# A change to a kernel

A Trainium2 kernel in Tile. Each change is traced through the code before it is run; then its result is given, and at the end why.

## The inputs

The reference program's inputs, by name, type and shape:

~~~text
x: float32 [8, 256, 512]
ctx_2048: float32 [8, 256, 512]
L0_xattn_ssm_kernel: float32 [32, 512]
L0_xattn_D: float32 [32]
L0_ffn_w1: float32 [2048, 512]
L0_ffn_b1: float32 [2048]
L0_ffn_w2: float32 [512, 2048]
L0_ffn_b2: float32 [512]
L1_xattn_context_lens: int32 [1]
L1_xattn_Wq: float32 [512, 512]
L1_xattn_bq: float32 [512]
L1_xattn_gq: float32 [512]
L1_xattn_Wk: float32 [512, 512]
L1_xattn_bk: float32 [512]
L1_xattn_gk: float32 [512]
L1_xattn_Wv: float32 [512, 512]
L1_xattn_bv: float32 [512]
L1_xattn_Wk_img: float32 [512, 512]
L1_xattn_bk_img: float32 [512]
L1_xattn_gk_img: float32 [512]
L1_xattn_Wv_img: float32 [512, 512]
L1_xattn_bv_img: float32 [512]
L1_xattn_Wo: float32 [512, 512]
L1_xattn_bo: float32 [512]
L1_ffn_wa: float32 [512, 16]
L1_ffn_rg: float32 [16, 512, 256]
L1_ffn_rgb: float32 [16, 256]
L1_ffn_rw1: float32 [16, 512, 256]
L1_ffn_rb1: float32 [16, 256]
L1_ffn_rw2: float32 [16, 256, 512]
L1_ffn_rb2: float32 [16, 512]
L1_ffn_sg: float32 [2, 512, 256]
L1_ffn_sgb: float32 [2, 256]
L1_ffn_sw1: float32 [2, 512, 256]
L1_ffn_sb1: float32 [2, 256]
L1_ffn_sw2: float32 [2, 256, 512]
L1_ffn_sb2: float32 [2, 512]
~~~

## The kernel

This version passes the check below. Parts that the changes do not touch are left out, as marked.

~~~python
from contextlib import ExitStack, contextmanager
import concourse.bass as bass
import concourse.tile as tile
from concourse import mybir
from concourse.masks import make_identity
from concourse._compat import with_exitstack
F32 = mybir.dt.float32
BF16 = mybir.dt.bfloat16
AF = mybir.ActivationFunctionType
ALU = mybir.AluOpType
AX = mybir.AxisListType
PSUM = bass.MemoryType.PSUM
DRAM = bass.MemoryType.DRAM
P = 128
B, S, D = 8, 256, 512
DC = D // P
NT = B * S
H, HD = 32, 8
EXT = 12
PAIRS = 36
YSTEP = 64
FF = 2048
# ... lines 23 to 32 left out
LN_EPS = 1e-5
# ... lines 34 to 37 left out
def view(t, offset, dims):
    return bass.AP(tensor=t.tensor, offset=t.offset + offset, ap=[list(t.ap[0])] + dims)
# ... lines 40 to 42 left out
    first = len(block.bb.instructions)
# ... lines 44 to 58 left out
def tile_kernel(ctx: ExitStack, tc: tile.TileContext, a: dict, out: bass.AP):
    nc = tc.nc
    const = ctx.enter_context(tc.tile_pool(name="const", bufs=1))
    stat = ctx.enter_context(tc.tile_pool(name="stat", bufs=6))
# ... lines 63 to 73 left out
    ln_eps, ln_eps2 = column(LN_EPS, "ln_eps"), column(LN_EPS * LN_EPS, "ln_eps2")
# ... lines 75 to 82 left out
    xs = const.tile([P, 2, B, D], F32, name="xs")
    xv = a["x"].rearrange("(b h p) d -> p h b d", p=P, h=2)
    def load_rows(h):
        for b in range(B):
            nc.sync.dma_start(xs[:, h, b, :], xv[:, h, b, :])
# ... lines 88 to 116 left out
    def moments(tiles, name):
        mv = stat.tile([P, len(tiles), 2], F32, tag="mv", name=f"{name}_mv")
        for i, t in enumerate(tiles):
            moment(mv[:, i, :], t, f"{name}{i}")
        return mv
    def transposed(pool, src, name, tag, chunks=range(DC)):
        ps = pool.tile([P, DC, P], F32, tag=tag, name=name)
        for at, c in enumerate(chunks):
# ... lines 125 to 131 left out
    psA = tc.tile_pool(name="psA", bufs=2, space=PSUM)
    pp = psA.__enter__()
    class Ternary:
# ... lines 135 to 140 left out
        def load(self, i):
            raw = fp.tile([P, FF], F32, tag="big", bufs=4, name=f"{self.name}_raw{i}")
            k = self.wT.shape[0] // self.n
            nc.scalar.dma_start(
                raw.rearrange("p (j f) -> p j f", f=self.wT.shape[1]),
                self.wT[i * k : (i + 1) * k, :].rearrange("(j p) f -> p j f", p=P),
            )
            self.raws.append(raw)
# ... lines 149 to 157 left out
        def scales(self):
            name = self.name
            tot = pp.tile([P, 1], F32, tag="tr", name=f"{name}_tot")
# ... lines 161 to 202 left out
    def root(ve, name):
# ... lines 204 to 212 left out
    class Pair:
        def __init__(self, g):
            half, b0 = g // 4, 2 * (g % 4)
            self.nm, self.g = f"f{g}", g
            self.T = [xs[:, half, b0 + i, :] for i in range(2)]
        def moments(self):
            self.mv = moments(self.T, self.nm)
            self.factor()
        def factor(self):
            ve = stat.tile([P, 2], F32, tag="rs_ve", name=self.nm + "a_ve")
            affine(ve, self.mv[:, :, 1], 1.0 + LN_EPS, ln_eps2)
            self.r = root(ve, self.nm + "a")
        def rounded(self):
            nm, xc = self.nm, fp.tile([P, 2, D], F32, tag="xc", bufs=2, name=self.nm + "_xc")
            self.xc = xc
            for i in range(2):
                nc.vector.tensor_scalar(
                    xc[:, i, :], self.T[i], self.mv[:, i, 0:1], None, ALU.subtract
# ... lines 231 to 238 left out
        def gradually(self):
            nm = self.nm
            self.mv = stat.tile([P, 2, 2], F32, tag="mv", name=nm + "_mv")
            for i in range(2):
                moment(self.mv[:, i, :], self.T[i], f"{nm}{i}")
                yield
            nmean = stat.tile([P, 2], F32, tag="nmr", bufs=2, name=nm + "_nm")
            times(nmean, self.mv[:, :, 0], -1.0)
# ... lines 247 to 249 left out
            for i in range(2):
                nc.scalar.activation(
                    self.xc[:, i, :], self.T[i], AF.Identity, bias=nmean[:, i : i + 1]
# ... lines 253 to 286 left out
        def turn_x(self):
            nm = self.nm
            self.xq = []
            for i in range(2):
                ps = transposed(pp, self.xc[:, i, :], f"{nm}_xT{i}", "tr")
                xq = fp.tile([P, DC, P], BF16, tag="xq", bufs=2, name=f"{nm}_xq{i}")
                nc.scalar.activation(xq, ps, AF.Identity, bias=nmagic)
                self.xq.append(xq)
        def turn_u(self):
            nm = self.nm
            ps = pp.tile([P, 2, P], F32, tag="tr", name=nm + "_uT")
# ... lines 298 to 300 left out
            nc.scalar.copy(self.ub, ps)
            self.hs = []
            for i in range(2):
                k = (2 * self.g + i) % 6
                pool, bufs = (fp, 4) if k < 4 else (fm, 2)
                self.hs.append(pool.tile([P, FF], F32, tag="big", bufs=bufs, name=f"{nm}_h{i}"))
            self.hsum = stat.tile([P, 2, 2], F32, tag="hsum", name=nm + "_hsum")
        def hidden(self, i, half):
            hp = pp.tile([P, FF // 2], F32, tag="conv", name=f"{self.nm}_hp{i}{half}")
# ... lines 310 to 344 left out
        def scales(self):
            nm = self.nm
            ve = stat.tile([P, 2], F32, tag="rs_ve", name=nm + "h_ve")
            affine(ve, self.hss, 1.0 / FF, ln_eps)
            self.rh = root(ve, nm + "h")
        def rounded_back(self):
            nm = self.nm
            qh, ah, _ = quant_scales(self.hmax, self.rh, nm + "hq")
# ... lines 353 to 357 left out
                )
            self.hq = [None, None]
        def turn_back(self, i, f):
            if f == 0:
                self.hq[i] = fp.tile([P, FC, P], BF16, tag="hq", bufs=2, name=f"{self.nm}_hq{i}")
            ps = transposed(pp, self.hs[i][:, f * D : (f + 1) * D], f"{self.nm}_hT{i}{f}", "tr")
            nc.scalar.activation(
                self.hq[i][:, f * DC : (f + 1) * DC, :], ps, AF.Identity, bias=nmagic
            )
        def back(self, i):
            op = pp.tile([P, D], F32, tag="mm", bufs=2, name=f"{self.nm}_op{i}")
            for c in range(FC):
                nc.tensor.matmul(
                    op, lhsT=self.hq[i][:, c, :], rhs=w2q[:, c, :], start=(c == 0), stop=(c == FC - 1)
                )
            self.op = op
        def update(self, i):
            T = self.T[i]
            nc.vector.scalar_tensor_tensor(T, self.op, self.s2[:, i : i + 1], T, ALU.mult, ALU.add)
            nc.gpsimd.tensor_tensor(T, T, b2b, ALU.add)
    dpool = ctx.enter_context(tc.tile_pool(name="dram", bufs=1, space=DRAM))
    xd = dpool.tile([XROWS, D], F32, name="xd")
    yd = dpool.tile([XROWS + P, D], F32, name="yd")
    blank = const.tile([P, P], F32, name="blank")
    nc.gpsimd.memset(blank, 0.0)
    fill = lambda: nc.sync.dma_start(
        xd.rearrange("(p j) (c q) -> p (j c) q", p=P, q=P),
        blank.unsqueeze(1).to_broadcast([P, XROWS // P * DC, P]),
    )
    mix = tc.tile_pool(name="mix", bufs=2, side="right")
    mp = mix.__enter__()
    kp = fp.tile([H, 640], F32, tag="big", bufs=4, name="kp")
    nc.vector.memset(kp, 0.0)
    nc.scalar.dma_start(kp[:, P - 1 : P - 1 + D], a["ssm_kernel"])
    dcol = mp.tile([H, 1], F32, bufs=1, name="dcol")
    nc.scalar.dma_start(dcol, a["D"])
    G = 2
    A = DC * B
    kgs = fp.tile([P, 2, A, G * HD], F32, tag="xc", bufs=2, name="kgs")
    def load_group(g):
        kg = kgs[:, g % 2, :, :]
        queue = nc.sync if g else nc.scalar
        queue.dma_start(kg, a["ctxG"][g].rearrange("p (a n) -> p a n", n=G * HD))
        return kg
    kg0 = load_group(0)
    loads = in_order(tc, ("SP",))
    loads.__enter__()
    load_rows(0)
    nc.vector.tensor_tensor(kp[:, P - 1 : P], kp[:, P - 1 : P], dcol, ALU.add)
    kpd = dpool.tile([H, 640], F32, name="kpd")
    nc.scalar.dma_start(kpd, kp)
    nc.scalar.activation(stat.tile([P, 1], F32, tag="first", bufs=1, name="first"), zero, AF.Sqrt, bias=zero)
    qT = mp.tile([P, DC, NT], F32, bufs=1, name="qT")
    xns = fp.tile([P, 2, D], F32, tag="xc", bufs=2, name="xns")
    PERM = [0, 3, 1, 2]
    def turned(xn, nm, t0):
        ps = transposed(pp, xn, nm, "tr", PERM)
        return lambda copy: copy(qT[:, :, t0 : t0 + P], ps)
    def minus_mean(mv, r, n, name):
        nmr = stat.tile([P, n], F32, tag="nmr", bufs=2, name=name)
        nc.vector.scalar_tensor_tensor(nmr, mv[:, :, 0], -1.0, r, ALU.mult, ALU.mult)
        return nmr
    def first_norm():
        by_act, by_dve = (
            fp.tile([P, 4, D], F32, tag="big", bufs=4, name=f"xn0_{q}") for q in range(2)
        )
        mv = stat.tile([P, B, 2], F32, tag="mv0", bufs=1, name="ln0_mv")
        for b in range(B):
# ... lines 426 to 450 stand in the diff
            moment(mv[:, b, :], xs[:, 1, b, :], f"ln1_{b}")
            if b < B - 1:
                yield
        rest = rsqrt(mv[:, :, 1], ln_eps, B, "ln1")
        yield
        r = rest()
        nmr = minus_mean(mv, r, B, "ln1_nmr")
        for b in range(0, B + 2, 2):
            if b:
                for i in (b - 2, b - 1):
                    turned(xns[:, i % 2, :], f"q1_{i}", i * S + P)(nc.scalar.copy)
            if b < B:
                for i in (b, b + 1):
                    nc.scalar.activation(
                        xns[:, i % 2, :], xs[:, 1, i, :], AF.Identity,
                        bias=nmr[:, i : i + 1], scale=r[:, i : i + 1],
                    )
            yield
    def mixed(half):
        for b in range(B):
            t0 = b * S + half * P
            ps = pp.tile([P, D], F32, tag="tr", name=f"mix{b}_{half}")
            for c in range(DC):
                nc.tensor.transpose(
                    ps[:, c * P : (c + 1) * P], qT[:, PERM.index(c), t0 : t0 + P], ident
                )
            nc.vector.tensor_tensor(xs[:, half, b, :], xs[:, half, b, :], ps, ALU.add)
            yield
    qTv = qT.rearrange("p c (b n) -> p (c b) n", n=S)
    def wrap(dst, src, second=nc.scalar.copy):
        src = src.rearrange("p a (h i) -> p a h i", i=HD)
        nc.scalar.copy(dst[:, :, :, 0:HD], src)
        second(dst[:, :, :, HD:EXT], src[:, :, :, 0 : EXT - HD])
    late = []
    for n in range(2):
        t = mp.tile([P, A, 3, 11], F32, bufs=1, name=f"late{n}")
        nc.gpsimd.memset(t, 0.0)
        late.append(t)
    def pairs_of(g, kg):
        kx = mp.tile([P, DC * B, G, EXT], F32, tag="kx", name=f"kx{g}")
        wrap(kx, kg)
        kv = mp.tile([P, A * G, PAIRS], F32, tag="kv", name=f"kv{g}")
        nc.gpsimd.tensor_tensor(
            view(kv, 0, [[PAIRS, A * G], [HD, 4], [1, HD]]),
            view(kx, 0, [[EXT, A * G], [0, 4], [1, HD]]),
            view(kx, 0, [[EXT, A * G], [1, 4], [1, HD]]),
            ALU.mult,
        )
        nc.gpsimd.tensor_tensor(
            kv[:, :, 32:36],
            view(kx, 0, [[EXT, A * G], [1, 4]]),
            view(kx, 4, [[EXT, A * G], [1, 4]]),
            ALU.mult,
        )
        return kv
    def rows_of(g, second=nc.scalar.copy):
        qx = mp.tile([P, DC * B, G, EXT], F32, tag="qx", name=f"qx{g}")
        wrap(qx, qTv[:, :, g * G * HD : (g + 1) * G * HD], second)
        return qx
    def group(g):
        return pairs_of(g, load_group(g) if g > 1 else kg1), rows_of(g)
    def sums(h, wl, wh, c1):
        nc.vector.tensor_tensor(wh, wl[:, :, 0:2, :], wh, ALU.add)
        nc.vector.tensor_tensor(wl[:, :, 2, :], wl[:, :, 2, :], wh[:, :, 0, :], ALU.add)
        nc.vector.tensor_tensor(wh[:, :, 1, :], wl[:, :, 2, :], wh[:, :, 1, :], ALU.add)
    def finish(h, wl, wh, c1):
        nc.vector.tensor_tensor(
            qTv[:, :, h * HD : (h + 1) * HD], wh[:, :, 1, :], c1[:, :, 0:HD], ALU.add
        )
    tps = []
    def load_filter():
        h = len(tps)
        if h < H:
            tps.append(mp.tile([P, D], F32, tag="tp", bufs=3, name=f"tp{h}"))
            row = kpd[h : h + 1, :]
# ... lines 526 to 553 stand in the diff
                view(wc, l2 * A2 * 33 + 1, [[33, A2], [12, 3], [1, HD]]),
                view(y, HD, [[YSTEP, A2], [HD, 3], [1, HD]]),
                view(qx, q0, [[G * EXT, A2], [0, 3], [1, HD]]),
                ALU.mult,
            )
            for d, w in ((0, wl[:, at, 0:2, :]), (2, wh[:, at, :, :])):
                nc.vector.tensor_tensor(
                    w,
                    view(y, d * HD, [[YSTEP, A2], [HD, 2], [1, HD]]),
                    view(qx, q0 + d, [[G * EXT, A2], [1, 2], [1, HD]]),
                    ALU.mult,
                )
            nc.vector.tensor_tensor(
                view(wl, l2 * A2 * 24 + 16, [[24, A2], [4, 2], [1, 4]]),
                view(y, 32, [[YSTEP, A2], [0, 2], [1, 4]]),
                view(qx, q0 + 4, [[G * EXT, A2], [4, 2], [1, 4]]),
                ALU.mult,
            )
            if l2 == 0:
                between()
        if unfinished:
            finish(*unfinished)
        c1 = mp.tile([P, A, 11], F32, bufs=1, tag="c1", name=f"c1_{h}")
        nc.gpsimd.tensor_tensor(c1, wc[:, :, 0, :], wc[:, :, 1, :], ALU.add)
        nc.gpsimd.tensor_tensor(c1, c1, wc[:, :, 2, :], ALU.add)
        nc.gpsimd.tensor_tensor(c1[:, :, 0:3], c1[:, :, 0:3], c1[:, :, 8:11], ALU.add)
        return h, wl, wh, c1
# ... lines 581 to 593 stand in the diff
    norm1, mixed0, bias_rows = second_norm(), mixed(0), bias_parts()
    ahead = [p.gradually() for p in pairs[:2]]
    def between():
        if unfinished:
            sums(*unfinished)
        if 1 <= h <= 13:
            next(norm1)
        elif 17 <= h <= 24:
            next(mixed0)
        elif h > 24:
            next(ahead[0], None)
        for _ in range((0, 1, 3)[max(h - H + 3, 0)]):
            next(ahead[1])
    for g in range(H // G):
        kv, qx = following
        for hh in range(G):
# ... lines 610 to 616 stand in the diff
                (w1t if g == 3 else w2t).total()
        if g in (1, 2):
            w1t.sum(2 * g - 2)
            w1t.sum(2 * g - 1)
        elif g == 3:
            w1t.scales()
        elif g == 5:
            tc.keep_in_program_order(nc.scalar.preload_act_table_set("gelu_and_others"))
        elif g in (6, 7, 8, 9):
            w1t.round(len(w2t.raws))
            w2t.load(len(w2t.raws))
        elif g == 11:
            w2t.scales()
        elif 11 < g < 15:
            w2t.round(g - 12)
            if g == 14:
                w2t.round(3)
        if g in (8, 9):
            w2t.sum(g - 8)
        elif g == 10:
            w2t.sum(2)
            w2t.sum(3)
            nc.scalar.dma_start(b2b, a["w2b"].partition_broadcast(P))
        if g in (9, 10, 12):
            next(bias_rows, None)
    sums(*unfinished)
    finish(*unfinished)
    mixed1 = mixed(1)
    NTT = 2 * B
    wa = const.tile([P, DC, 32], F32, name="wa")
    nc.gpsimd.memset(wa, 0.0)
    nc.sync.dma_start(wa[:, :, 0:E], a["wa"].rearrange("(c p) e -> p c e", p=P))
    gb = const.tile([P, SH + E, EC], F32, name="gb")
    nc.sync.dma_start(gb, a["gb"])
    eb1 = const.tile([P, SH + E, EC], F32, name="eb1")
    nc.sync.dma_start(eb1, a["eb1"])
    sel = const.tile([P, E], F32, name="sel")
    nc.gpsimd.tensor_tensor(sel, ident[:, 0:E], ident[:, 32 : 32 + E], ALU.add)
    nc.gpsimd.tensor_tensor(sel, sel, ident[:, 64 : 64 + E], ALU.add)
    nc.gpsimd.tensor_tensor(sel, sel, ident[:, 96 : 96 + E], ALU.add)
    dmv = const.tile([P, NTT, 2], F32, name="dmv")
    dr = const.tile([P, NTT], F32, name="dr")
    class Root:
        def __init__(self, v, k, eps, name):
            self.name = name
            self.ve = stat.tile([P, 2], F32, tag="rs_ve", name=f"{name}_ve")
            affine(self.ve, v, k, eps)
        def log(self):
            s = stat.tile([P, 2], F32, tag="rs_s", name=f"{self.name}_s")
            self.r0 = stat.tile([P, 2], F32, tag="rs_r0", name=f"{self.name}_r0")
            nc.scalar.activation(s, self.ve, AF.Ln, bias=zero)
            nc.scalar.activation(self.r0, s, AF.Exp, bias=zero, scale=-0.5)
        def newton(self):
            return newton(self.ve, self.r0, 2, self.name)
    def squares(pool, nm, i, pre, ss):
        junk = pool.tile([P, D], F32, tag="junk", name=f"{nm}_junk{i}")
        nc.scalar.activation(
            junk, pre[:, i, :], AF.Square, bias=zero, accum_out=ss[:, i : i + 1]
        )
    def head_major(pool, psum, nm, pre, gain):
        dst = pool.tile([P, DC, S], F32, tag=nm[:2], name=nm + "_T")
        for i in range(2):
            ps = transposed(psum, pre[:, i, :], f"{nm}_tr{i}", "tr")
            half = dst[:, :, i * P : (i + 1) * P]
            if gain is None:
                nc.scalar.copy(half, ps)
            else:
                nc.vector.tensor_tensor(
                    half, ps, gain.unsqueeze(2).to_broadcast([P, DC, P]), ALU.mult
                )
        return dst
    gqk = const.tile([P, DC], F32, name="gqk")
    def project(psum, nm, lT, w, i):
        t = psum.tile([P, D], F32, tag="mm", name=f"{nm}_mm{i}")
        for c in range(DC):
            nc.tensor.matmul(
                t, lhsT=lT[:, c, i * P : (i + 1) * P], rhs=w[:, c, :],
                start=(c == 0), stop=(c == DC - 1),
            )
        return t
    class Batch:
# ... lines 698 to 703 stand in the diff
            r = root.newton()
            for i in range(2):
                nc.vector.tensor_scalar(pre[:, i, :], pre[:, i, :], r[:, i : i + 1], None, ALU.mult)
# ... lines 707 to 723 stand in the diff
                    )
            if k in (2, 4):
                self.scaled(self.root, self.pre)
                self.done = self.pre
            if k in (0, 1):
# ... lines 729 to 737 stand in the diff
                if k == 2:
                    self.qpre, self.qss = self.columns("q")
                self.biased("q", self.xT, self.qpre, self.qss, k - 2)
            if k == 3:
                self.pre = self.qpre
            if k in (4, 5):
                if k == 4:
                    self.v = self.kpool.tile([P, 2, D], F32, tag="v", name=f"v{b}")
                nc.vector.tensor_tensor(
                    self.v[:, k - 4, :], project(self.psum, f"v{b}", self.cx, wsb["Wv"], k - 4), wsb["bv"], ALU.add
                )
        def biased(self, n, lT, pre, ss, i):
            nc.vector.tensor_tensor(
                pre[:, i, :], project(self.psum, f"{n}{self.b}", lT, wsb["W" + n], i), wsb["b" + n], ALU.add
            )
            self.to_square = (f"{n}{self.b}", i, pre, ss)
        def end(self, k):
            b = self.b
            self.turned(k)
            if k < 4:
                squares(self.kpool, *self.to_square)
            if k in (1, 3):
                ss = self.kss if k == 1 else self.qss
                self.root = Root(ss, 1.0 / D, rms_eps, f"{'kq'[k // 2]}{b}")
        def turned(self, k):
            b = self.b
            if k == 1:
                self.xT = self.qpool.tile([P, DC, S], F32, tag="xT", name=f"xT{b}")
                for i in range(2):
                    ps = transposed(self.psum, self.xn[i], f"xTp{b}{i}", "tr")
                    nc.scalar.copy(self.xT[:, :, i * P : (i + 1) * P], ps)
            if k == 3:
                self.kT = head_major(self.kpool, self.psum, f"kT{b}", self.done, None)
            if k == 5:
                self.qT = head_major(self.qpool, self.psum, f"qT{b}", self.done, gqk)
    def more_mixed():
        for _ in range(2):
            next(mixed1)
    one, two, three = pairs[:3]
    one.turn_x()
    one.turn_u()
    one.hidden(0, 0)
    for _ in ahead[1]:
        pass
    more_mixed()
    one.hidden(0, 1)
    more_mixed()
    one.hidden(1, 0)
    more_mixed()
    one.hidden(1, 1)
    more_mixed()
    mix.__exit__(None, None, None)
    aw = tc.tile_pool(name="aw", bufs=1, side="right")
    awp = aw.__enter__()
    wsb = {}
    for n in ("Wk", "Wv", "Wq", "Wo"):
        wsb[n] = awp.tile([P, DC, D], F32, name=f"{n}_sb")
        nc.sync.dma_start(wsb[n], a[n].rearrange("(c p) f -> p c f", p=P))
    for n in ("bk", "bv", "bq", "bo"):
        wsb[n] = awp.tile([P, D], F32, name=f"{n}_sb")
        nc.sync.dma_start(wsb[n], a[n].partition_broadcast(P))
    for n in ("gq", "gk"):
        wsb[n] = awp.tile([P, DC], F32, name=f"{n}_sb")
        nc.sync.dma_start(wsb[n], a[n])
    tc.keep_in_program_order(fill())
    tc.keep_in_program_order(
        nc.sync.dma_start(
            yd[NB * P + NO1 * Q :, :].rearrange("(p j) (c q) -> p (j c) q", p=P, q=P),
            blank.unsqueeze(1).to_broadcast([P, ((NO - NO1) * Q // P + 1) * DC, P]),
        )
    )
    first = tc.tile_pool(name="first", bufs=1, side="right")
    fk = first.__enter__()
    more = tc.tile_pool(name="more", bufs=2, side="right")
    fm = more.__enter__()
    two.turn_x()
    two.turn_u()
    one.centre()
    two.hidden(0, 0)
    three.moments()
    one.largest(0)
    two.hidden(0, 1)
    one.squares(0)
    three.rounded()
    two.hidden(1, 0)
    one.largest(1)
    one.squares(1)
    three.turn_x()
    one.scales()
    two.hidden(1, 1)
    three.turn_u()
    one.rounded_back()
    for g in range(2, 8 + 2):
        p = pairs[g] if g < 8 else None
        mid = pairs[g - 1] if g < 9 else None
        last = pairs[g - 2]
        left = pairs[g - 3] if g > 2 else None
        coming = pairs[g + 1] if g + 1 < 8 else None
        if g == 4:
            nc.vector.scalar_tensor_tensor(
                gqk, wsb["gq"], NHD**-0.5, wsb["gk"], ALU.mult, ALU.mult
# ... lines 839 to 844 stand in the diff
            )
        def turn_back(i, half):
# ... lines 847 to 854 stand in the diff
        if left:
            left.back(1)
        if mid:
            mid.centre()
            mid.largest(0)
        if left:
            left.update(1)
        if p and g > 2:
            p.turn_u()
        if mid:
            mid.squares(0)
        if p:
            p.hidden(0, 0)
        elif mid:
            mid.squares(1)
            more.__exit__(None, None, None)
            second = tc.tile_pool(name="second", bufs=1, side="right")
            batch.qpool = second.__enter__()
        turn_back(0, 0)
        if coming:
            coming.moments()
        if mid:
            mid.largest(1)
        prepare(0)
        if p:
            p.hidden(0, 1)
        turn_back(0, 1)
        if coming:
            coming.rounded()
        prepare(1)
        if p:
            p.hidden(1, 0)
        turn_back(1, 0)
        last.back(0)
        if mid and p:
            mid.squares(1)
        if mid:
            mid.scales()
        last.update(0)
        prepare(2)
        turn_back(1, 1)
        if p:
            p.hidden(1, 1)
        if mid:
            mid.rounded_back()
# ... lines 900 to 906 stand in the diff
    loads.__exit__(None, None, None)
    ffn.__exit__(None, None, None)
    psA.__exit__(None, None, None)
    with tc.tile_pool(name="att", bufs=2) as ap_, tc.tile_pool(
        name="psC", bufs=2, space=PSUM
    ) as pc:
        attention = in_order(tc)
        attention.__enter__()
        class Step:
            def __init__(self, batch, i, cp, p, oT):
                self.batch, self.b, self.i, self.cp, self.p, self.oT = batch, batch.b, i, cp, p, oT
                self.nm = f"{batch.b}{i}{cp}{p}"
            def scores(self, other):
                kT, qT = self.batch.kT, self.batch.qT
                self.sc, other.sc = (
                    pc.tile([P, 2, 2, S], F32, tag="sc", name=f"sc{s.nm}") for s in (self, other)
                )
                for cc in range(2):
                    for r in range(4):
                        rows = slice(r * NHD, (r + 1) * NHD)
                        c = 2 * self.cp + cc
                        nc.tensor.matmul(
                            (self, other)[r // 2].sc[:, r % 2, cc, :], lhsT=qT[rows, c, self.i * P : (self.i + 1) * P],
                            rhs=kT[rows, c, :], start=True, stop=True,
                        )
            def largest(self):
                self.mx = stat.tile([P, 4], F32, tag="mx", name=f"mx{self.nm}")
                nc.vector.tensor_reduce(
                    self.mx, self.sc.rearrange("p r c k -> p (r c) k"), AX.X, ALU.max, negate=True
                )
            def exps(self):
                self.pr = ap_.tile([P, 2, 2, S], F32, tag="pr", bufs=4, name=f"pr{self.nm}")
                self.den = stat.tile([P, 4], F32, tag="den", name=f"den{self.nm}")
                for h in range(4):
                    nc.scalar.activation(
                        self.pr[:, h // 2, h % 2, :], self.sc[:, h // 2, h % 2, :], AF.Exp,
                        bias=self.mx[:, h : h + 1], accum_out=self.den[:, h : h + 1],
                    )
            def normalise(self):
                rden = stat.tile([P, 4], F32, tag="rden", name=f"rden{self.nm}")
                nc.vector.reciprocal(rden, self.den)
                flat = self.pr.rearrange("p r c k -> p (r c) k")
                nc.gpsimd.tensor_tensor(
                    flat, flat, rden.unsqueeze(2).to_broadcast([P, 4, S]), ALU.mult
                )
            def turn(self):
                self.pts = []
                for rr in range(2):
                    pt = pc.tile([P, 2, 2, P], F32, tag="tr", name=f"pt{self.nm}{rr}")
                    for cc in range(2):
                        for k in range(2):
                            nc.tensor.transpose(
                                pt[:, cc, k, :], self.pr[:, rr, cc, k * P : (k + 1) * P], ident
                            )
                    pts = ap_.tile([P, 2, 2, P], F32, tag="pts", bufs=8, name=f"pts{self.nm}{rr}")
                    if rr:
                        nc.scalar.copy(pts, pt)
                    else:
                        nc.vector.tensor_copy(pts, pt)
                    self.pts.append(pts)
            def values(self, before):
                pts = before.pts + self.pts
                cp, v = self.cp, self.batch.v
                op = pc.tile([P, 2, P], F32, tag="mm", name=f"o{self.nm}")
                for cc in range(2):
                    for k in range(2):
                        for r in range(4):
                            d0 = (4 * (2 * cp + cc) + r) * NHD
                            nc.tensor.matmul(
                                op[r * NHD : (r + 1) * NHD, cc, :], lhsT=v[:, k, d0 : d0 + NHD],
                                rhs=pts[r][:, cc, k, :], start=(k == 0), stop=(k == 1),
                            )
                nc.scalar.copy(self.oT[:, 2 * cp : 2 * cp + 2, :], op)
        def project_out(b, i, oT):
            T = xs[:, i, b, :]
            fo = pc.tile([P, D], F32, tag="mm", name=f"fo{b}{i}")
            for c in range(DC):
                nc.tensor.matmul(
                    fo, lhsT=oT[:, c, :], rhs=wsb["Wo"][:, c, :], start=(c == 0), stop=(c == DC - 1)
                )
            nc.vector.tensor_tensor(T, T, fo, ALU.add)
            nc.gpsimd.tensor_tensor(T, T, wsb["bo"], ALU.add)
        class Norm:
            def __init__(self, b):
                self.at = slice(2 * b, 2 * b + 2)
                for i in range(2):
                    st = stat.tile([P, 6], F32, tag="bn", name=f"d{b}_bn{i}")
                    nc.vector.bn_stats(st, xs[:, i, b, :])
                    nc.vector.bn_aggr(dmv[:, 2 * b + i, :], st)
                self.root = Root(dmv[:, self.at, 1], 1.0, ln_eps, f"d{b}")
            def factor(self):
                nc.vector.tensor_copy(dr[:, self.at], self.root.newton())
        batches[1].kpool = batches[1].qpool = ap_
        batches[1].psum = pc
        steps = []
        for b in range(B):
            for i in range(2):
                oT = ap_.tile([P, DC, P], F32, tag="oT", name=f"oT_{b}{i}")
                steps += [(b, i, cp, p, oT) for cp in range(2) for p in range(2)]
        for n in range(len(steps) + 4):
            coming = None
# ... lines 1008 to 1014 stand in the diff
                if k < 6 and steps[n].b + 1 < B:
                    coming = batches[steps[n].b + 1]
            if 0 < n <= len(steps):
                steps[n - 1].normalise()
            if coming:
                coming.begin(k)
            if k == 7 and n > 8:
                finished.root.log()
            if n < len(steps) and n % 2:
                steps[n].exps()
            if n < len(steps) and n % 2 == 0:
                steps[n].scores(steps[n + 1])
                steps[n].largest()
            if 2 <= n < len(steps) + 2:
                steps[n - 2].turn()
            if n < len(steps) and n % 2 == 0:
                steps[n + 1].largest()
                steps[n].exps()
# ... lines 1033 to 1038 stand in the diff
                finished.factor()
            if 3 <= n < len(steps) + 3 and steps[n - 3].p:
                steps[n - 3].values(steps[n - 4])
            if n >= 4 and steps[n - 4].cp and steps[n - 4].p:
                project_out(steps[n - 4].b, steps[n - 4].i, steps[n - 4].oT)
        finished = Norm(B - 1)
        finished.root.log()
        finished.factor()
        attention.__exit__(None, None, None)
    second.__exit__(None, None, None)
    first.__exit__(None, None, None)
    aw.__exit__(None, None, None)
    mo = ctx.enter_context(tc.tile_pool(name="moe", bufs=1))
    experts = ctx.enter_context(tc.tile_pool(name="experts", bufs=3))
    pd = ctx.enter_context(tc.tile_pool(name="psD", bufs=4, space=PSUM))
    TB = 512
    def weights(names, e, name):
        src = [a[n][e] if isinstance(e, int) else a[n][bass.ds(e, 1)].rearrange("o d f -> (o d) f") for n in names]
        gu = experts.tile([P, DC, 2, EF], F32, tag="gu", bufs=5, name=f"{name}_gu")
        for k in range(2):
            nc.sync.dma_start(gu[:, :, k, :], src[k].rearrange("(c p) f -> p c f", p=P))
        w2 = experts.tile([P, EC, D], F32, tag="w2", bufs=4, name=f"{name}_w2")
        nc.sync.dma_start(w2, src[2].rearrange("(c p) f -> p c f", p=P))
        return gu, w2
    xTs = [
        experts.tile([P, DC, TB], F32, tag="gu", bufs=5, name=f"xT{tb}") for tb in range(2)
    ] + [mo.tile([P, DC, TB], F32, name=f"xT{tb}") for tb in (2, 3)]
    shared_names = ("sg", "sw1", "sw2")
    shw = [weights(shared_names, e, f"s{e}") for e in range(SH)]
    sb = experts.tile([P, SH, D], F32, tag="xr", bufs=2, name="sb")
    for e in range(SH):
        nc.sync.dma_start(sb[:, e, :], a["eb2"][E + e : E + e + 1].to_broadcast([P, D]))
    srow = mo.tile([P, D], F32, name="srow")
    base = mo.tile([P, E], F32, name="base")
    nc.gpsimd.iota(
        base, pattern=[[NS * P, E]], base=0, channel_multiplier=0,
        allow_small_or_imprecise_dtypes=True,
    )
    blockno = mo.tile([P, NO], F32, name="blockno")
    nc.gpsimd.iota(
        blockno, pattern=[[1, NO]], base=0, channel_multiplier=0,
        allow_small_or_imprecise_dtypes=True,
    )
    rev = mo.tile([P, E], F32, name="rev")
    for e in range(E):
        nc.gpsimd.memset(rev[:, e : e + 1], float(E - e))
    nc.gpsimd.tensor_tensor(srow, sb[:, 0, :], sb[:, 1, :], ALU.add)
    b1rows = dpool.tile([E, 2, EF], F32, name="b1rows")
    def bias_rows_out():
        for k, cols in enumerate((gb, eb1)):
            ps = pd.tile([E * EC, P], F32, tag="gh", name=f"b1T{k}")
            nc.tensor.transpose(ps, cols[:, SH:, :].rearrange("p e c -> p (e c)"), ident)
            rows = mo.tile([P, TB], F32, tag="ge", bufs=2, name=f"b1s{k}")[0 : E * EC, 0:P]
            nc.scalar.copy(rows, ps)
            nc.scalar.dma_start(b1rows[:, k, :].rearrange("e (c p) -> e c p", p=P), rows)
    stage = in_order(tc)
    stage.__enter__()
    tile_of = lambda t: xs[:, t % 2, t // 2, :]
    lg = pd.tile([P, NTT, E], F32, tag="po", name="lg")
    def normed(t, name):
        xn = mo.tile([P, D], F32, tag="xn", bufs=8, name=name)
        nc.vector.tensor_scalar(
            xn, tile_of(t), dmv[:, t, 0:1], dr[:, t : t + 1], ALU.subtract, ALU.mult
        )
        return xn
    def tiles_in(tb):
        for j in range(TB // P):
            t = tb * (TB // P) + j
            ps = transposed(pd, normed(t, f"dxn{t}"), f"dxT{t}", "gh")
            nc.scalar.copy(xTs[tb][:, :, j * P : (j + 1) * P], ps)
# ... lines 1109 to 1122 left out
    def gate_up(tb, e, f, w):
        gp = pd.tile([P, TB], F32, tag="gh", name=f"gp{e}_{tb}{f}")
# ... lines 1125 to 1129 left out
        up = pd.tile([P, TB], F32, tag="gh", name=f"up{e}_{tb}{f}")
# ... lines 1131 to 1136 left out
    def gated(tb, e, f, gu, yT):
        gp, up = gu
        ge = mo.tile([P, TB], F32, tag="ge", bufs=2, name=f"ge{e}_{tb}{f}")
# ... lines 1140 to 1161 left out
    slot = mo.tile([P, 2, NTT], mybir.dt.uint32, name="slot")
    over = mo.tile([P, 1], mybir.dt.int32, name="over")
    expert = mo.tile([P, NO], mybir.dt.int32, name="expert")
    def route():
# ... lines 1166 to 1172 left out
        for k in range(2):
# ... lines 1174 to 1183 left out
            hot.append(oh)
# ... lines 1185 to 1240 left out
        for t in range(NTT):
            xn = normed(t, f"dxs{t}")
            for k in range(2):
                ins = nc.gpsimd.indirect_dma_start(
                    out=xd, out_offset=offset(ap=slot[:, k, t : t + 1], axis=0),
                    in_=xn, in_offset=None,
# ... lines 1247 to 1249 left out
                scatters.append(ins)
# ... lines 1251 to 1264 left out
    class Unit:
# ... lines 1266 to 1275 left out
        def turn(self):
            self.xT = mo.tile([P, DC, NS * P], F32, tag="xTe", bufs=2, name=f"{self.name}_xT")
            for i in range(self.n // P):
                ps = transposed(pd, self.xr[:, i, :], f"{self.name}_xTp{i}", "gh")
                nc.scalar.copy(self.xT[:, :, i * P : (i + 1) * P], ps)
        def turn_back(self):
            pass
        def products(self):
            n = self.n
            self.y = mo.tile([P, EC, NS * P], F32, tag="y", bufs=2, name=f"{self.name}_y")
            for f in range(EC):
                gu = []
                for k in range(2):
# ... lines 1289 to 1294 left out
                    gu.append(ps)
# ... lines 1296 to 1313 left out
    class Double:
        def __init__(self, j):
# ... lines 1316 to 1321 left out
            for s in range(2):
                e = nc.sync.value_load(expert[0:1, 2 * j + s : 2 * j + s + 1], min_val=0, max_val=E - 1)
                self.w.append(weights(("rg", "rw1", "rw2"), e, f"{self.name}{s}"))
# ... lines 1325 to 1331 left out
        def turn(self):
            self.xT = mo.tile([P, DC, NS * P], F32, tag="xTe", bufs=2, name=f"{self.name}_xT")
            ps = transposed(pd, self.xr[:, 0, :], f"{self.name}_xTp", "gh")
            nc.scalar.copy(self.xT[:, :, 0:P], ps)
# ... lines 1336 to 1351 left out
        def turn_back(self):
# ... lines 1353 to 1355 left out
            nc.scalar.copy(self.y[:, :, 0:P], ps)
# ... lines 1357 to 1384 left out
    for (tb, e, f), n in zip(rest, (2, 2, 3, 3, 3, 3, 2)):
        gated(tb, e, f, gate_up(tb, e, f, shw[e]), yTs[tb])
        for _ in range(n):
# ... lines 1388 to 1394 left out
    for _ in pieces:
# ... lines 1396 to 1402 left out
    for i in range(len(order)):
        if i + 1 < len(order):
            units.append(order[i + 1]())
# ... lines 1406 to 1415 left out
    def gathered(t, rows, k):
        yg = mo.tile([P, D], F32, tag="xn", bufs=8, name=f"yg{t}{k}")
# ... lines 1418 to 1435 left out
    for tb in (2, 3):
        yT = hidden_rows(tb)
        for e in range(SH):
            for f in range(EC):
                gated(tb, e, f, gate_up(tb, e, f, shw[e]), yT)
                for _ in range(2 if tb + e + f > 2 else 0):
# ... lines 1442 to 1468 left out
def kernel(**inputs):
# ... lines 1470 to 1474 left out
    rev = ctx.T[::-1]
    ctx_g = rev.reshape(DC, P, B, H // 2, 16).transpose(3, 1, 0, 2, 4).reshape(H // 2, P, DC * B * 16)
    ctx_b = rev.reshape(DC, P, B, S).transpose(2, 1, 0, 3).reshape(B, P, DC * S)
    columns = lambda v: v.reshape(-1, P).T
    by_expert = lambda s, r: np.concatenate([s, r]).reshape(SH + E, EC, P).transpose(2, 0, 1)
    laid = {
# ... lines 1481 to 1485 left out
        "w1T": a["L0_ffn_w1"].T,
        "w1b": a["L0_ffn_b1"],
        "w2T": a["L0_ffn_w2"].T,
# ... lines 1489 to 1517 left out
    return r.results[0]["out"].reshape(B, S, D)
~~~

## The check

Each version is built for the chip and then run in the instruction-level simulator with its race detector on. The run must end, and the outputs must be finite and agree with the reference within bounds. A version can fail by a data race, a semaphore race, a deadlock, NaN or inf, wrong values, a read of memory that it has not written, or a refusal by the build. The simulator fills memory that was never written with NaN and refuses most reads of bytes that still belong to an earlier tile. Tile gives a tile its slot at its first write; tiles of one tag take their slots in the order in which the code first writes them, while other ready work may be reordered; a deadlock over slots is found when the kernel is built.

## Change 1, to the kernel above

~~~diff
--- before.py
+++ after.py
@@ -426,25 +426,20 @@
             moment(mv[:, b, :], xs[:, 0, b, :], f"ln0_{b}")
         r = rsqrt(mv[:, :, 1], ln_eps, B, "ln0")()
         nmr = minus_mean(mv, r, B, "ln0_nmr")
-        copies = []
+        first_products()
         for i in range(4):
             nc.scalar.activation(
                 by_act[:, i, :], xs[:, 0, i, :], AF.Identity, bias=nmr[:, i : i + 1],
                 scale=r[:, i : i + 1],
             )
-            copies.append((turned(by_act[:, i, :], f"q0_{i}", i * S), nc.scalar.copy))
             j = 4 + i
             nc.vector.tensor_scalar(
                 by_dve[:, i, :], xs[:, 0, j, :], mv[:, j, 0:1], r[:, j : j + 1],
                 ALU.subtract, ALU.mult,
             )
-            copies.append((turned(by_dve[:, i, :], f"q0_{j}", j * S), nc.vector.tensor_copy))
-            if i:
-                for _ in range(2):
-                    to_place, copy = copies.pop(0)
-                    to_place(copy)
-        for to_place, copy in copies:
-            to_place(copy)
+        for i in range(4):
+            turned(by_act[:, i, :], f"q0_{i}", i * S)(nc.scalar.copy)
+            turned(by_dve[:, i, :], f"q0_{4 + i}", (4 + i) * S)(nc.vector.tensor_copy)
     def second_norm():
         mv = stat.tile([P, B, 2], F32, tag="mv1", bufs=1, name="ln1_mv")
         for b in range(B):
@@ -526,28 +521,30 @@
             nc.sync.dma_start(
                 tps[h], bass.AP(tensor=row.tensor, offset=row.offset, ap=[[1, P], [1, D]])
             )
-    def head(h, kv, qx, between):
+    def product(h, kv, l2):
+        y = pp.tile([P, 2, B, YSTEP], F32, tag="conv", name=f"y{h}_{l2}")
+        for ll in range(2):
+            lc = PERM[2 * l2 + ll]
+            for mc in range(lc + 1):
+                dl = (lc - mc) * P
+                m0 = (DC - 1 - mc) * B
+                nc.tensor.matmul(
+                    y[:, ll, :, 0:PAIRS],
+                    lhsT=tps[h][:, dl : dl + P],
+                    rhs=view(kv, (m0 * G + h % G) * PAIRS, [[G * PAIRS, B], [1, PAIRS]]),
+                    start=(mc == 0),
+                    stop=(mc == lc),
+                )
+        return y
+    def head(h, kv, qx, between, made=()):
         hh = h % G
-        tp = tps[h]
         load_filter()
         wl = fp.tile([P, A, 3, HD], F32, tag="hq", bufs=2, name=f"wl{h}")
         wh = pp.tile([P, A, 2, HD], F32, tag="mm", name=f"wh{h}")
         wc = late[h % 2]
         A2 = 2 * B
         for l2 in range(DC // 2):
-            y = pp.tile([P, 2, B, YSTEP], F32, tag="conv", name=f"y{h}_{l2}")
-            for ll in range(2):
-                lc = PERM[2 * l2 + ll]
-                for mc in range(lc + 1):
-                    dl = (lc - mc) * P
-                    m0 = (DC - 1 - mc) * B
-                    nc.tensor.matmul(
-                        y[:, ll, :, 0:PAIRS],
-                        lhsT=tp[:, dl : dl + P],
-                        rhs=view(kv, (m0 * G + hh) * PAIRS, [[G * PAIRS, B], [1, PAIRS]]),
-                        start=(mc == 0),
-                        stop=(mc == lc),
-                    )
+            y = made[l2] if made else product(h, kv, l2)
             at = slice(l2 * A2, (l2 + 1) * A2)
             q0 = l2 * A2 * G * EXT + hh * EXT
             nc.vector.tensor_tensor(
@@ -581,13 +578,17 @@
     mixing = in_order(tc)
     mixing.__enter__()
     kv0 = pairs_of(0, kg0)
-    kg1 = load_group(1)
     load_filter()
     load_filter()
+    kg1 = load_group(1)
     load_rows(1)
     b1c = stat.tile([P, FC], F32, tag="b1c", bufs=1, name="b1c")
     nc.sync.dma_start(b1c, a["w1b"].rearrange("(p c) -> p c", p=P))
+    made = []
+    def first_products():
+        made.append(product(0, kv0, 0))
     first_norm()
+    made.append(product(0, kv0, 1))
     following = kv0, rows_of(0, nc.vector.tensor_copy)
     unfinished = None
     pairs = [Pair(g) for g in range(8)]
@@ -610,7 +611,7 @@
             h = g * G + hh
             if hh == 0 and g + 1 < H // G:
                 following = group(g + 1)
-            unfinished = head(h, kv, qx, between)
+            unfinished = head(h, kv, qx, between, () if h else made)
             if h < 4:
                 w1t.load(h)
             if hh == 0 and g in (3, 11):
@@ -698,6 +699,8 @@
         def __init__(self, b, pools, psum):
             self.b, self.psum = b, psum
             self.kpool, self.qpool = pools
+        def load(self):
+            b = self.b
             self.cx = (self.kpool or fk).tile([P, DC, S], F32, tag="cx", name=f"cx{b}")
             nc.sync.dma_start(self.cx, a["ctxB"][b].rearrange("p (c n) -> p c n", n=S))
         def scaled(self, root, pre):
@@ -707,17 +710,21 @@
         def columns(self, n):
             pre = (self.kpool if n == "k" else self.qpool).tile([P, 2, D], F32, tag="pre", name=f"{n}{self.b}_pre")
             return pre, stat.tile([P, 2], F32, tag="ss", name=f"{n}{self.b}_ss")
+        def moments(self):
+            b = self.b
+            self.mv = moments([xs[:, i, b, :] for i in range(2)], f"c{b}")
+            self.root = Root(self.mv[:, :, 1], 1.0, ln_eps, f"c{b}")
         def begin(self, k):
-            if k in (1, 2, 4):
+            if k in (0, 2, 4):
                 self.root.log()
         def middle(self, k):
             b = self.b
             T = [xs[:, i, b, :] for i in range(2)]
-            if k == 1:
+            if k == 0:
                 r = self.root.newton()
                 self.xn = []
                 for i in range(2):
-                    self.xn.append(self.qpool.tile([P, D], F32, tag="xn", name=f"cxn{b}{i}"))
+                    self.xn.append(self.qpool.tile([P, D], F32, tag="xn", bufs=2, name=f"cxn{b}{i}"))
                     nc.vector.tensor_scalar(
                         self.xn[i], T[i], self.mv[:, i, 0:1], r[:, i : i + 1],
                         ALU.subtract, ALU.mult,
@@ -729,9 +736,6 @@
                 if k == 0:
                     self.kpre, self.kss = self.columns("k")
                 self.biased("k", self.cx, self.kpre, self.kss, k)
-            if k == 0:
-                self.mv = moments(T, f"c{b}")
-                self.root = Root(self.mv[:, :, 1], 1.0, ln_eps, f"c{b}")
             if k == 1:
                 self.pre = self.kpre
             if k in (2, 3):
@@ -839,6 +843,8 @@
             )
         if g == 7:
             batch = Batch(0, (fk, None), pp)
+            batch.load()
+            following = Batch(1, (None, None), None)
         if g == 8:
             tc.keep_in_program_order(
                 nc.scalar.preload_act_table_set("natural_log_exp_and_others")
@@ -847,8 +853,12 @@
             for f in (2 * half, 2 * half + 1):
                 last.turn_back(i, f)
         def prepare(k):
+            if g == 9 and k == 2:
+                following.moments()
             if g == 8 or g == 9 and k < 2:
                 k += 4 * (g - 8)
+                if k == 0:
+                    batch.moments()
                 batch.begin(k)
                 batch.middle(k)
                 batch.end(k)
@@ -900,7 +910,8 @@
         prepare(3)
         if coming:
             coming.turn_x()
-    batches = [batch, Batch(1, (None, None), None)]
+    batches = [batch, following]
+    following.load()
     pairs[7].back(1)
     pairs[7].update(1)
     mixing.__exit__(None, None, None)
@@ -1008,7 +1019,7 @@
             k = n % 8
             if n < len(steps):
                 if k == 0 and 0 < steps[n][0] < B - 1:
-                    batches.append(Batch(steps[n][0] + 1, (ap_, ap_), pc))
+                    batches[-1].load()
                 if n % 2 == 0:
                     for j in (n, n + 1):
                         steps[j] = Step(batches[steps[j][0]], *steps[j][1:])
@@ -1033,6 +1044,9 @@
             if coming:
                 coming.middle(k)
                 coming.end(k)
+            if k == 7 and n + 9 < len(steps):
+                batches.append(Batch((n + 9) // 8, (ap_, ap_), pc))
+                batches[-1].moments()
             if k == 6 and n > 8:
                 finished = Norm((n - 14) // 8)
             elif k == 7 and n > 8:
~~~

### Trace

1. The diff in order.
 - `first_norm`: calls `first_products()` after `nmr`; all four activation/`tensor_scalar` pairs come first, then eight `turned` (tag "tr", `qT`).
 - `head`: matmuls move to `product(h, kv, l2)` (tag "conv"); `made` supplies ready tiles.
 - Setup: `kg1 = load_group(1)` moves after two `load_filter()`; `made` holds y0_0 and y0_1.
 - Main loop: passes `() if h else made`.
 - `Batch`: `load()` and `moments()` split out; the first root log, newton and `xn` writes move from k=1 to k=0; `xn` gets `bufs=2`.
 - FFN loop: `following` becomes Batch 1; moments at g=8 (batch 0) and g=9 (batch 1).
 - Attention: load at k=0, next Batch and its moments at k=7.

2. Names. `first_products`, `made` and `kv0` are bound before `first_norm()` runs, so the closure resolves. Inside the method `Batch.moments`, the bare `moments(...)` skips class scope and reaches the outer function, as in `Pair.moments`. `following` is reused, but `kv, qx = following` belongs to the group loop, which ends before g==7. `prepare` reads it only at g==9. All names are bound in time.

3. Is product 0 given written operands? `tps[0]` and `tps[1]` are DMA-filled by the two `load_filter()` calls, and `kv0` by `pairs_of(0, kg0)`; all precede the call in program order. `(m0 * G + h % G) * PAIRS` equals the former `hh` form. For l2=0, PERM gives lc=0 and 3: one and four matmuls; for l2=1, lc=1 and 2: two and three. Index `dl` reaches 3*128, and 384+128=512 is the width of `tp`. Ten matmuls as before.

4. PSUM. `y` is 2*8*64 fp32 = 4096 bytes, two banks; each `ll` fills one bank (8*64*4 = 2048), so each `start=` group has its own zero region, as the PSUM page of the Trainium skill describes. psA holds conv 2*2, tr 2*1, mm 2*1 = 8 banks, unchanged. y0_0 and y0_1 occupy both conv slots until head(0). Does anything ask for conv in between? The transposes use "tr"; `rows_of`, `group(1)` and `pairs_of` use no PSUM. head(0) takes `made[0]` and `made[1]`; head(1) then takes slot 0 after y0_0's vector readers. No cycle.

5. Could the reordered `first_norm` block? ACT does four activations, then four copies; DVE four `tensor_scalar`, then four copies; PE transposes act0, dve0, act1 and so on. With two "tr" slots, the third transpose waits for act0's or dve0's copy, and each of these needs only its own transpose. `by_act` and `by_dve` are fully separate tiles. Columns: `i*S` and `(4+i)*S` cover all eight batches of half 0. Closed.

6. SP order: `load_rows(0)`, two filter loads, kg1, `load_rows(1)`. The filter loads wait on `kpd`, written from the scalar queue after `kp`; that chain needs nothing from kg1 or half 1. `kgs[:, 1]` is still written before `pairs_of(1)`. In head(0), `load_filter` takes the third of three "tp" slots; head(1)'s load reuses slot 0 after y0's matmuls, which are already issued. No wait closes a ring.

7. Batch 0, g=8, k=0. `batch.qpool = second.__enter__()` stands before `prepare(0)`. `batch.load()` ran at g=7. Rows b=0 belong to pairs 0 and 4; pair 4's `update(1)` is at g=7 (`left = pairs[4]`), so moments read finished rows. Then `begin(0)` logs that root, `middle(0)` runs newton and writes `xn`, and `end(1)` transposes it. The table preload at g==8 precedes the log, and the last gelu `hidden` was at g=7.

8. Is `xn` with later readers a slot cycle? `second` has `bufs=1`; with one slot, `xn[1]` at k=0 would wait on a transpose at k=1, behind later DVE work that it blocks. `bufs=2` gives each tile a slot. The memory freed by `more` held hidden tiles of pairs 2 and 5 and the `junk` tile; pair 5's last `turn_back` is at g=7, and pair 7's `squares` stand before `more.__exit__`. Closed.

9. Roots by k: k=0 logs the moments root; `end(1)` makes the k root, logged at 2 and used by `scaled`; `end(3)` makes the q root, logged at 4. `self.kpre` is made at k=0 and `self.pre` set at 1. No root is used before its creation.

10. Batch 1. Moments at g=9, `prepare(2)`, rows b=1 final from pairs 0 and 4. `following.load()` after the loop takes the one "cx" slot of `fk` after batch 0's v product at k=5 (`prepare(1)` of g=9), its position before. n=0 calls `begin(0)` on `batches[1]`, whose root exists; pools are set before the loop.

11. Later batches; len(steps)=8*2*4=64. n=7: (16)//8=2 appended, with moments. n=8: steps[8][0]=1, so `batches[-1]` is 2 and loads before `middle(0)`. n=47: 56<64, batch 7; n=48 loads it. n=55: 64<64 is false; n=56 has b=7, not below B-1. Moments of batch b+1 read rows that no `project_out` has touched. In "rs_ve", with six slots, a Norm's ve (k=6) and the next batch's (k=7) are live together briefly; both are consumed by the next step. Closed.

12. Space. FFN phase: `second` = xn 4096 + xT 4096 + pre 4096 + qT 4096 = 16384, exactly the two 8192-byte "big" tiles of `more`. Attention phase: att 94208, aw about 41024, first 18432, second 16384, xs 32768: 202816 of about 208 KiB. About 10 KB remains for other constants and stat columns. The visible ones are blank, wa and ident near 1.5 KB, several under 300 bytes, and stat tags of 32-byte slots times six. These plausibly sum to 7 to 9 KB, but several declarations are left out, so the total cannot be formed. Growth is 2048 bytes.

13. Weighing. Index, slot and order checks close. The riskiest new access is the early `xn` write at k=0 held until k=1; `bufs=2` closes it. The residual doubt is SBUF room in the attention phase, possible but not shown. The forecast is a pass.

Verdict before the run: it passes the check (chance of passing: 77 in 100).

### Result

The version passed the check. It also gave the right result on a Trainium2 chip.

## Why change 1 passed

A near version deadlocked:

~~~text
DeadlockException: Deadlock detected!
Tile cx1_3772 (needed by I-3773, InstDMACopy from kernel.py::705) is waiting for a slot of tag 'cx' of pool 'first' (bufs=1); all of that tag's slots are held by cx0_3229.
Tile cxn01_3480 (needed by I-3481, InstTensorScalarPtr from kernel.py::728) is waiting for a slot of tag 'xn' of pool 'second' (bufs=1); all of that tag's slots are held by cxn00_3478.
Tile xTp00_3511 (needed by I-3512, InstMatmult from kernel.py::125) is waiting for a slot of tag 'tr' of pool 'psA' (bufs=2); all of that tag's slots are held by f6_hT02_3492, f6_hT03_3498.
[cut]
~~~

From that version to this one:

~~~diff
--- before.py
+++ after.py
@@ -725,5 +725,5 @@
                 self.xn = []
                 for i in range(2):
-                    self.xn.append(self.qpool.tile([P, D], F32, tag="xn", name=f"cxn{b}{i}"))
+                    self.xn.append(self.qpool.tile([P, D], F32, tag="xn", bufs=2, name=f"cxn{b}{i}"))
                     nc.vector.tensor_scalar(
                         self.xn[i], T[i], self.mv[:, i, 0:1], r[:, i : i + 1],
~~~

The easiest place to break was the `xn` pair. The change moves the writes of `self.xn[0]` and `self.xn[1]` from k=1 to k=0, while the transposes that read them stay in `turned` under `if k == 1`. So both tiles must be live across a whole step, and for batch 0 the pool is `second`, opened with `bufs=1`. The added `bufs=2` gives each its own slot.

The near version lacks only that argument. Its message says `cxn01` waits for a slot of tag `xn` with `bufs=1`, held by `cxn00`. `cxn00` is released only after its transpose into `xTp00`, and `xTp00` waits for a "tr" slot held by `f6_hT02` and `f6_hT03`. Those tiles come from `turn_back(0, 1)`, written between `prepare(0)` and `prepare(1)`. The rest of the ring is cut from the message; likely the blocked `tensor_scalar` stands ahead of work on its in-order queue that must run before those "tr" tiles are freed. The `cx1` wait is likely a consequence, since `cx0` is read until k=5.

Before the change the writes and the transposes were both in k=1, with `middle(1)` directly before `end(1)`, so one slot could be handed over. The rule comes from the message and the code: tiles of one tag that are live together need that many slots.

The trace in hindsight. Step 8 decided it: it predicted that with one slot "`xn[1]` at k=0 would wait on a transpose at k=1", which the near version's message shows.

Recounts agree: 16384 bytes for `second` (4096 each for two `xn`, `xT`, `pre`, `qT` would be 20480 only if `xn` were counted per slot at 4096; a [P, D] fp32 tile is 2048, so the pair is 4096), 64 steps, the last append at n=47.

Step 12 rested on left-out declarations ("the total cannot be formed"); the pass settles that the build finds room. Step 11's brief overlap in "rs_ve" is settled as far as the build goes.

To carry over. When a change moves the writes of several same-tag tiles to an earlier stage than their readers, count the tiles live together against that tag's `bufs`, and check what is issued between the two stages.
